# A change to a kernel

A Trainium2 kernel in raw Bass. Each change is traced through the code before it is run; then its result is given, and at the end why.

## The inputs

From the reference program:

~~~python
kernel_name = 'mk_seq_postln_d1_jaxref_r4_9fa705'
~~~

The reference program's inputs, by name, type and shape:

~~~text
L0_attn_x: float32 [8, 1024, 256]
L0_attn_w_qkv: float32 [768, 256]
L0_attn_b_qkv: float32 [768]
L0_attn_w_lepe: float32 [256, 1, 3]
L0_attn_b_lepe: float32 [256]
L0_ffn_k0: bool [512, 1024]
L0_ffn_k1: bool [1024, 1024]
L0_ffn_k2: bool [1024, 256]
L0_ffn_s0: float32 []
L0_ffn_s1: float32 []
L0_ffn_s2: float32 []
~~~

## The kernel

This version passes the check below. Parts that the changes do not touch are left out, as marked.

~~~python
from contextlib import ExitStack
import numpy as np
import concourse.bass as bass
from concourse import mybir
ALU = mybir.AluOpType
ACT = mybir.ActivationFunctionType
AXIS_XY = mybir.AxisListType.XY
AXIS_X = mybir.AxisListType.X
F32 = mybir.dt.float32
I32 = mybir.dt.int32
F16 = mybir.dt.float16
U8 = mybir.dt.uint8
P = 128
NB, N, C = 8, 1024, 256
H, D = 16, 16
F = 1024
T = N // P
KC = C // P
KF = F // P
PAIRS = H // 2
STEPS = NB * PAIRS * T
BATCH = PAIRS * T
RING = 4
V_RING = 3
HALVES = 5
LEAD = 4
BUFFERS = 3
PARTS = 2
ROWS = P // 2
STACK = 3 * D
LIMIT_SCALE = 2.0 ** 12
MAX_ONES = 2.0 ** 15
LIMIT_INPUT = 2.0 ** 14
LEAST_INPUT = 1e-20
EPS = 1e-5
H_SCALE = 2.0 ** 11
Y0_SCALE = 2.0 ** 6
Y1_SCALE = 2.0 ** -4
ELU_OPS, ROTATE_OPS, SPLIT_OPS = 4, 6, 6
SIDE_OPS = ELU_OPS + ROTATE_OPS + SPLIT_OPS
SCALE_OPS = (2, 5)
BOUND_OPS = (2, 3)
PART_OPS = 3 * KC
LEPE_OPS = 14
MAX_LOAD = 16 * 2 * PARTS
LN_OPS = T
LOAD = 16 * 8
O_ROWS_STEP, RECIPROCAL_STEP, MAX_ROWS_STEP = 2, 3, 5
Q_AT = 6
V_AT = {1: (46, 47, 48, 49)}
K_AT, SCALE_AT = {1: 22}, ({}, {1: 28})
STATS_AT = {**{6 + t // 2: (0, t) for t in range(0, T, 2)}, 27: (1, 4), 29: (1, 6), 59: (1, 0), 61: (1, 2)}
MOMENTS_AT = {10: 0, 31: 1}
NORMALISE_AT = ({13: 0, 14: 2, 15: 4, 16: 6}, {37 + t: t for t in range(T)})
COPY_V_AT = {3: (0, 1, 2, 3, 4, 5), 1: (7,), 5: (7,)}
WEIGHTS_AT = tuple(s for s in range(10, BATCH) if s % T in (1, 4, 5, 6, 7) and not 22 <= s <= 26)[:2 * KF + KF // 2]
INPUT_MAXIMA_AT, BOUND_AT = 55, 59
def k_at(c):
    return K_AT.get(c, 28)
def spacing(c):
    return 1 if c == 1 else 2
def v_at(c):
    return V_AT.get(c, (46, 51, 52, 53))
def scale_at(c, which):
    return SCALE_AT[which].get(c, (15, 40)[which])
def pieces_of(unit):
    return [(unit, part) for part in range(2 if unit[0] in ("L1", "L2") else 1)]
def proj_units(c, which):
    return [("proj", c, 2 * which + ct, half) for ct in range(2) for half in range(2)]
def hT_units(m, th):
    return [("hT", m, th, kc) for kc in range(KC)]
def hidden_units(layer, m, th, us=range(KF)):
    return [(layer, m, th, u) for u in us]
def out_units(m, th):
    return [("L2", m, th, i) for i in range(2)]
def v_units(c):
    return [("V", c, i) for i in range(4)]
START_UNITS = [*proj_units(0, 0), *proj_units(0, 1), ("scale", 0, 0), ("scale", 0, 1), *v_units(0),
               ("bound", 0), ("bound", 1)]
TAIL = NB - 1
WARM_UP = 14
LATE_UNITS = [("L1", TAIL - 1, 1, KF - 1), *out_units(TAIL - 1, 1)]
END_UNITS = [*LATE_UNITS, *hT_units(TAIL, 0), *hT_units(TAIL, 1),
             *hidden_units("L0", TAIL, 0), *hidden_units("L1", TAIL, 0), *hidden_units("L0", TAIL, 1),
             *out_units(TAIL, 0), *hidden_units("L1", TAIL, 1), *out_units(TAIL, 1)]
def dealt():
    at = {s: [] for s in range(STEPS)}
    def deal(step, units, a_step=1):
        for i, piece in enumerate(piece for u in units for piece in pieces_of(u)):
            at[step + i // a_step].append(piece)
    for c in range(1, NB):
        b = (c - 1) * BATCH
        for i, unit in enumerate(proj_units(c, 0)):
            deal(b + Q_AT + spacing(c) * i, [unit])
        deal(b + scale_at(c, 0), [("scale", c, 0)])
        for i, unit in enumerate(proj_units(c, 1)):
            deal(b + k_at(c) + spacing(c) * i, [unit])
        deal(b + scale_at(c, 1), [("scale", c, 1)])
        for step, unit in zip(v_at(c), v_units(c)):
            deal(b + step, [unit])
        if c + 1 < NB:
            deal(b + BOUND_AT, [("bound", c + 1)])
    for m in range(NB - 1):
        b = (m + 1) * BATCH
        deal(b + 19, hT_units(m, 0), 2)
        deal(b + 20, hT_units(m, 1), 2)
        deal(b + 22, hidden_units("L0", m, 0), 2)
        if m < TAIL - 1:
            deal(b + 26, hidden_units("L1", m, 0, range(1)))
            for i, piece in enumerate(piece for u in hidden_units("L1", m, 0, range(1, 3)) for piece in pieces_of(u)):
                at[b + 29 + 2 * i].append(piece)
            deal(b + 36, hidden_units("L1", m, 0, range(3, KF)))
            deal(b + 47, hidden_units("L0", m, 1), 2)
            deal(b + 54, out_units(m, 0))
            deal(b + 58, hidden_units("L1", m, 1, range(6)))
            for i, piece in enumerate(piece for u in hidden_units("L1", m, 1, range(6, KF)) for piece in pieces_of(u)):
                at[b + 71 + 2 * i].append(piece)
            deal(b + 79, out_units(m, 1))
        else:
            deal(b + 26, hidden_units("L1", m, 0))
            deal(b + 42, hidden_units("L0", m, 1), 2)
            deal(b + 46, out_units(m, 0))
            deal(b + 50, hidden_units("L1", m, 1, range(KF - 1)))
    for pieces in at.values():
        pieces.sort(key=lambda piece: piece[0][0] not in ("scale", "bound"))
    return at
DEALT = dealt()
def ends_unit(piece):
    return piece == pieces_of(piece[0])[-1]
def done_in(s):
    return [u for u, part in DEALT[s] if ends_unit((u, part))]
def early_products(s):
    if DEALT[s] or s == 0:
        return []
    if s % 2 == 1:
        return [2 * s - 2] if (s - 1) % T != 0 else []
    return [2 * s - 4 + len(early_products(s - 1))]
def products_behind(s):
    return range(2 * s - 4 + len(early_products(s - 1)) + len(early_products(s)), 2 * s) if s > 0 else ()
def own_units(s):
    n, kt = divmod(s, T)
    units = []
    if kt == O_ROWS_STEP and n > 0:
        units.append(("O rows", n - 1))
    if kt == MAX_ROWS_STEP and n + 1 < NB * PAIRS:
        units.append(("max rows", n + 1))
    return units
HIDDEN = ("hT", "L0", "L1")
READERS = {"S": ("scores", "scores"), "T": ("scores_T", "scores_T"), "proj": ("act", "act"),
           "hT": ("act", "dve"), "L0": ("act", "dve"), "L1": ("act", "dve"), "L2": ("dve", "dve"), "V": ("dve", "dve"),
           "O rows": ("act", "act"), "max rows": ("dve", "dve"), "scale": ("dve", "dve"), "bound": ("dve", "dve")}
def program_order():
    for u in START_UNITS:
        yield u, True, True, True
    for v in range(T + LEAD):
        if v == T + 1:
            yield ("max rows", 0), True, True, True
        for h in range(2):
            for half in range(2):
                yield ("S", v, h, half), True, True, True
    for s in range(STEPS):
        for i in range(4):
            if i == (1 if s % 2 == 1 else 0):
                for u in own_units(s):
                    yield u, True, True, True
                for u, part in DEALT[s]:
                    yield u, part == 0, ends_unit((u, part)), False
                for _ in early_products(s):
                    yield PV, False, False, False
            if s + T + LEAD < STEPS:
                yield ("S", s + T + LEAD, i % 2, i // 2), True, True, True
            yield ("T", s, 1 - i % 2, i // 2), True, True, True
            if i == s % 2:
                for u in done_in(s):
                    yield u, False, False, True
            if i == 1 and s % 2 == 0:
                for _ in products_behind(s):
                    yield PV, False, False, False
    for u in [("O rows", NB * PAIRS - 1), *END_UNITS]:
        yield u, True, True, True
PV = ("PV",)
WRITING = {"S": 0.25, "T": 0.25, "PV": 0.45, "O rows": 0.15, "max rows": 0.15, "scale": 0.1, "bound": 0.1}
DENSE_WRITING = 1.4
READING = {"scores": 0.62, "scores_T": 0.48, "act": 0.65, "dve": 0.65}
class Units:
    BANKS = 7
    def __init__(self, psum, full, free):
        self.psum, self.full, self.free = psum, full, free
        self.bank, self.before, self.nth_full, self.nth_free = {}, {}, {}, {}
        self.hi = {}
        full_count, free_count, user, waited = {}, {}, {}, {}
        pending, taken, free_at, engine_at, now = {}, set(), {}, {}, 0.0
        for u, takes, ends, read in program_order():
            if takes:
                self.bank[u] = min((bank for bank in range(self.BANKS) if bank not in taken),
                                   key=lambda bank: (free_at.get(bank, 0.0), bank))
                now = max(now, free_at.get(self.bank[u], 0.0))
                taken.add(self.bank[u])
                pending[u] = user.get(self.bank[u])
                user[self.bank[u]] = u
            if takes or ends or not read:
                now += WRITING.get(u[0], DENSE_WRITING)
            if ends:
                first, last = READERS[u[0]]
                full_count[first] = full_count.get(first, 0) + 1
                free_count[last] = free_count.get(last, 0) + 1
                self.nth_full[u], self.nth_free[u] = full_count[first], free_count[last]
                if u[0] in HIDDEN:
                    self.hi[u] = len(self.hi) + 1
            if read:
                done = now
                for reader in dict.fromkeys(READERS[u[0]]):
                    engine = "act" if reader in ("act", "scores_T") else "dve"
                    done = engine_at[engine] = max(done, engine_at.get(engine, 0.0)) + READING[reader]
                free_at[self.bank[u]] = done
                taken.remove(self.bank[u])
        for u, takes, ends, read in program_order():
            if takes:
                self.before[u] = None
                before = pending[u]
                if before is not None:
                    e, n = READERS[before[0]][1], self.nth_free[before]
                    if n > waited.get(e, 0):
                        self.before[u] = (e, n)
                        waited[e] = n
    def out(self, unit):
        return self.psum[:, self.bank[unit], :]
    def full_sem(self, unit):
        return self.full[READERS[unit[0]][0]]
    def free_sem(self, unit):
        return self.free[READERS[unit[0]][1]]
    def wait_free(self, eng, unit):
        if self.before[unit] is not None:
            e, n = self.before[unit]
            eng.wait_ge(self.free[e], n)
    def wait_full(self, eng, unit):
        eng.wait_ge(self.full_sem(unit), self.nth_full[unit])
    def wait_read(self, eng, unit):
        eng.wait_ge(self.free_sem(unit), self.nth_free[unit])
def wait(eng, sem, value):
    if value > 0:
        eng.wait_ge(sem, value)
def build(nc, x, xT, wT, b_qk, b_v, w_lepe, b_lepe, cos, sin, k0, k1, k2, s0, s1, s2, out):
    with ExitStack() as ctx:
        def sb(name, shape, dt):
            return ctx.enter_context(nc.sbuf_tensor(name, shape, dt))
        def sem(name):
            return ctx.enter_context(nc.semaphore(name))
        q_scratch = nc.dram_tensor("q_scratch", [NB, PARTS, 2, P, N], F16)
        k_scratch = nc.dram_tensor("k_scratch", [NB, PARTS, 2, P, N], F16)
# ... lines 251 to 259 left out
        w0 = sb("w0", [P, KC, F], F16)
        w1 = sb("w1", [P, KF, F], F16)
        w2 = sb("w2", [P, KF, C], F16)
        rope = sb("rope", [P, 2, N], F32)
        cos_sb, sin_sb = rope[:, 0], rope[:, 1]
        work = sb("work", [P, 4, N], F32)
        parts = sb("parts", [P, PARTS, N], F16)
        hT = sb("hT", [P, 2, KC, N], F16)
        h0T = sb("h0T", [P, 2, KF, N // 2], F16)
        h1T = sb("h1T", [P, 2, KF, N // 2], F16)
        o_sb = sb("o_sb", [P, 512], F32)
        lepe_rows = sb("lepe_rows", [P, 5, C], F32)
# ... lines 272 to 274 left out
        sums = sb("sums", [P, 2], F32)
# ... lines 276 to 307 left out
        def work_of(c, which):
            return work_k if which == 1 and c <= 1 else work[:]
        def rows_of(m):
            return rows[m % BUFFERS]
        def parts_of(t, n):
            return t[:].rearrange("p k n -> p (k n)").bitcast(F16).rearrange("p (k a n) -> p k a n", a=PARTS, n=n)
        x_staged = work[:, 0:KC]
        xT_parts, wT_parts = parts_of(xT_sb, N), parts_of(wT_sb, 3 * C)
        k0_u8 = stage0[:, 0:2 * KC * F].rearrange("p (k n) -> p k n", n=F)
        k2_u8 = stage0[:, 2 * KC * F:2 * KC * F + KF * C].rearrange("p (k n) -> p k n", n=C)
        k1_u8 = stage1[:, 0:KF * F].rearrange("p (k n) -> p k n", n=F)
        unit_banks = ctx.enter_context(nc.psum_tensor("unit_banks", [P, Units.BANKS, 512], F32))
        def bounds_done(c):
            return BOUND_OPS[0] + c * BOUND_OPS[1]
        o_bank = ctx.enter_context(nc.psum_tensor("o_bank", [P, 512], F32))
        unit_full = {"scores": sem("scores_full"), "scores_T": sem("scores_T_full"),
                     "act": sem("unit_full_for_act"), "dve": sem("unit_full_for_dve")}
        unit_free = {"scores": sem("scores_read"), "scores_T": sem("scores_T_read"),
                     "act": sem("unit_read_by_act"), "dve": sem("unit_read_by_dve")}
        w_q_loaded = sem("w_q_loaded")
        w_kv_loaded = sem("w_kv_loaded")
        bias_loaded = sem("bias_loaded")
        rows_loaded = sem("rows_loaded")
        start_hi = sem("start_hi")
        start_split = sem("start_split")
        start_rotated = sem("start_rotated")
        start_written = [sem(f"start_written_{i}") for i in range(2)]
        k_loaded = sem("k_loaded")
        s_loaded = sem("s_loaded")
        xT_loaded = sem("xT_loaded")
        x_loaded = sem("x_loaded")
        stack_loaded = [sem(f"stack_loaded{i}") for i in range(RING)]
        max_loaded = sem("max_loaded")
        edges_loaded = sem("edges_loaded")
        scratch_written = sem("scratch_written")
        out_stored = sem("out_stored")
        pool_setup = sem("pool_setup")
        dve_setup = sem("dve_setup")
        weights_ready = sem("weights_ready")
        max_joined = sem("max_joined")
        max_split = sem("max_split")
        sums_joined = sem("sums_joined")
        scale_made = sem("scale_made")
        in_max_taken = sem("in_max_taken")
        in_bound_joined = sem("in_bound_joined")
        bound_made = sem("bound_made")
        w_parts_made = sem("w_parts_made")
        x_parts_made = sem("x_parts_made")
        exp_scale_taken = sem("exp_scale_taken")
        pv_done = sem("pv_done")
        o_copied = sem("o_copied")
        v_copied = sem("v_copied")
        reciprocal_done = sem("reciprocal_done")
        attn_written = sem("attn_written")
        sum_ready = sem("sum_ready")
        lepe_done = sem("lepe_done")
        elu_done = sem("elu_done")
        split_done = sem("split_done")
        ln_stats = [sem(f"ln_stats{i}") for i in range(2)]
        ln_moments_made = [sem(f"ln_moments_made{i}") for i in range(2)]
        ln_powered = [sem(f"ln_powered{i}") for i in range(2)]
        ln_scale = [sem(f"ln_scale{i}") for i in range(2)]
        ln_done = [sem(f"ln_done{i}") for i in range(2)]
        tail_done = [sem(f"tail_normalised_by_dve{i}") for i in range(2)]
        hi_ready = sem("hi_ready")
        units = Units(unit_banks, unit_full, unit_free)
        block = ctx.enter_context(nc.Block())
        q_rows = q_scratch.ap().rearrange("b t c (i h) n -> b (t c i) (h n)", h=H)
        k_rows = k_scratch.ap().rearrange("b t c (i h) n -> b (t c i) (h n)", h=H)
        def rotate(combine, w, step):
            step(combine(w[:, 1], w[:, 2], sin_sb, ALU.mult))
            step(combine(w[:, 3], w[:, 0], cos_sb, ALU.mult))
            step(combine(w[:, 3], w[:, 3], w[:, 1], ALU.subtract))
            step(combine(w[:, 1], w[:, 0], sin_sb, ALU.mult))
            step(combine(w[:, 2], w[:, 2], cos_sb, ALU.mult))
            step(combine(w[:, 1], w[:, 1], w[:, 2], ALU.add))
        def pair_of_attn(n):
            j = n % PAIRS
            return attn[:, :, 2 * D * j:2 * D * (j + 1)].rearrange("p t (h d) -> p t h d", d=D)
        def o_of_pair(n):
            return o_rows_sb[:].rearrange("p (g c) -> p g c", c=32)[:, :, 0:D]\
                .rearrange("p (t h) d -> p t h d", h=2)
        def rden_of_pair():
            return rden[:].rearrange("p (t h) -> p t h", h=2).unsqueeze(3).to_broadcast([P, T, 2, D])
        @block.sync
        def _(sp):
            def load_q_stack(n):
                b, j, r = n // PAIRS, n % PAIRS, n % RING
                for h in range(2):
                    cols = slice((2 * j + h) * N, (2 * j + h + 1) * N)
                    hi, lo_end, row = slice(0, D), 2 * D, h * ROWS
                    sp.dma_start(q_stack[row:row + lo_end, r], q_rows[b, 0:lo_end, cols]).then_inc(stack_loaded[r], 16)
                    sp.dma_start(q_stack[row + lo_end:row + STACK, r], q_rows[b, hi, cols]).then_inc(stack_loaded[r], 16)
            def load_k_stack(n):
                b, j, r = n // PAIRS, n % PAIRS, n % RING
                for h in range(2):
                    cols = slice((2 * j + h) * N, (2 * j + h + 1) * N)
                    hi, lo_end, row = slice(0, D), 2 * D, h * ROWS
                    sp.dma_start(k_stack[row:row + D, r], k_rows[b, hi, cols]).then_inc(stack_loaded[r], 16)
                    sp.dma_start(k_stack[row + D:row + STACK, r], k_rows[b, 0:lo_end, cols])\
                      .then_inc(stack_loaded[r], 16)
            def load_max(n):
                units.wait_read(sp, ("max rows", n))
                for h in range(2):
                    for p in range(PARTS):
                        row = h * ROWS + STACK + p
                        sp.dma_start(q_stack[row:row + 1, n % RING].rearrange("o (t q) -> o t q", q=P),
                                     max_rows[h * T:(h + 1) * T, p, :]).then_inc(max_loaded, 16)
            def load_edges(c):
                units.wait_read(sp, ("V", c, 3))
                sp.dma_start(v_ext[1:P, 0, :], v_ext[0:P - 1, T, :]).then_inc(edges_loaded, 16)
                sp.dma_start(v_ext[0:P - 1, T + 1, :], v_ext[1:P, 1, :]).then_inc(edges_loaded, 16)
            def load_freed_stack(n):
                if n + RING < NB * PAIRS:
                    units.wait_full(sp, ("T", n * T + T - 1, 0, 1))
                    wait(sp, scratch_written, (n + RING) // PAIRS * 64)
                    load_q_stack(n + RING)
                    load_k_stack(n + RING)
            def store_out(m):
                sp.wait_ge(ln_done[1], (m + 1) * T)
                sp.dma_start(out[m], rows_of(m)[:]).then_inc(out_stored, 16)
            def store_tiles(first, end, by_act, by_dve):
                sp.wait_ge(ln_done[1], (NB - 1) * T + by_act)
                wait(sp, tail_done[1], by_dve)
                sp.dma_start(out[NB - 1][:, first:end], rows_of(NB - 1)[:, first:end]).then_inc(out_stored, 16)
            sp.dma_start(wT_sb[:, :, 0:2 * P], wT[:, :, 0:2 * P]).then_inc(w_q_loaded, 16)
            sp.dma_start(xT_sb[:], xT[0]).then_inc(xT_loaded, 16)
            sp.dma_start(bias_qk[:], b_qk).then_inc(bias_loaded, 16)
            sp.dma_start(wT_sb[:, :, 2 * P:], wT[:, :, 2 * P:]).then_inc(w_kv_loaded, 16)
            for i, s in enumerate((s0, s1, s2)):
                sp.dma_start(s_in[:, i:i + 1], s.partition_broadcast(P)).then_inc(s_loaded, 16)
            sp.dma_start(rope[:, 0], cos).then_inc(rows_loaded, 16)
# ... lines 440 to 446 left out
            sp.dma_start(k2_u8, k2.rearrange("(k p) n -> p k n", p=P)).then_inc(k_loaded, 16)
            for i, half in enumerate((parts[:], parts_b)):
                sp.wait_ge(start_split, i + 1)
                sp.dma_start(q_scratch.ap()[0, :, i].rearrange("t p n -> p t n"), half).then_inc(start_written[i], 16)
# ... lines 451 to 482 left out
            sp.wait_ge(out_stored, 16 * (NB + 2))
        @block.tensor
        def _(pe):
            def scores(v, h, half):
                r, t, row = v // T % RING, v % T, h * ROWS
                unit = ("S", v, h, half)
                units.wait_free(pe, unit)
                nc.tensor.matmul(units.out(unit), q_stack[row:row + STACK, r, t * P:(t + 1) * P],
                                 k_stack[row:row + STACK, r, half * 512:(half + 1) * 512],
                                 start=True, stop=True).then_inc(units.full_sem(unit), 1)
            def scores_T(s, h, half):
                r, kt = s // T % RING, s % T
                row, end = h * ROWS, h * ROWS + STACK + PARTS
                unit = ("T", s, h, half)
                units.wait_free(pe, unit)
                nc.tensor.matmul(units.out(unit), k_stack[row:end, r, kt * P:(kt + 1) * P],
                                 q_stack[row:end, r, half * 512:(half + 1) * 512],
                                 start=True, stop=True).then_inc(units.full_sem(unit), 1)
            def score_tiles(s, i):
                if s + T + LEAD < STEPS:
                    scores(s + T + LEAD, i % 2, i // 2)
                scores_T(s, 1 - i % 2, i // 2)
            def head_bounds(unit):
                _, c, w = unit
                pe.wait_ge(dve_setup, 3)
                pe.wait_ge(sums_joined, 2 * c + w + 1)
                units.wait_free(pe, unit)
                bank, total = units.out(unit), sums[:, w:w + 1]
                nc.tensor.matmul(bank[:, 0:1], same_head[:], total, start=True, stop=True, skip_group_check=True)
                nc.tensor.matmul(bank[:, 1:1 + H], total.to_broadcast([P, P]), head_mask[:], start=True, stop=True,
                                 skip_group_check=True).then_inc(units.full_sem(unit), 1)
            def weighted_v(x):
                s, half = divmod(x, 2)
                n, kt = divmod(s, T)
                if kt == 0 and half == 0:
                    pe.wait_ge(v_copied, n + 1)
                    wait(pe, o_copied, n)
                units.wait_read(pe, ("T", s, 0, half))
                for parity in range(2):
                    for h in range(2):
                        g = 2 * parity + h
                        p = probs[:, 2 * (x % HALVES) + h].rearrange("p (b f q) -> p b f q", f=2, q=P)
                        o = o_bank[32 * g:32 * g + 32, half * 256:(half + 1) * 256].rearrange("p (b q) -> p b q", q=P)
                        done = nc.tensor.matmul(o, v_pair[:, n % V_RING, kt, h, :], p[:, :, parity, :],
                                                start=kt == 0 and half == 0, stop=kt == T - 1, skip_group_check=True)
                done.then_inc(pv_done, 1)
            def max_rows_T(unit):
                pe.wait_ge(max_joined, unit[1] + 1)
                units.wait_free(pe, unit)
                nc.tensor.transpose(units.out(unit)[0:2 * T, 0:P], max_both[:], ident[:]).then_inc(units.full_sem(unit), 1)
            def o_rows(unit):
                pe.wait_ge(o_copied, unit[1] + 1)
                units.wait_free(pe, unit)
                for blk in range(4):
                    done = nc.tensor.transpose(units.out(unit)[:, blk * P:(blk + 1) * P],
                                               o_sb[:, blk * P:(blk + 1) * P], ident[:])
                done.then_inc(units.full_sem(unit), 1)
            def products(c, out, w, x, kc, w_moving=False):
                if c == 0:
                    terms = [(wT_sb[:, kc, w], xT_sb[:, kc, x])]
                else:
                    terms = [(wT_parts[:, kc, a, w], xT_parts[:, kc, b, x]) for a, b in ((0, 0), (0, 1), (1, 0))]
                for i, (ws, xs) in enumerate(terms):
                    kept, moved = (xs, ws) if w_moving else (ws, xs)
                    done = nc.tensor.matmul(out, kept, moved, start=kc == 0 and i == 0,
                                            stop=kc == KC - 1 and i == len(terms) - 1)
                return done
            def project(unit):
                _, c, ct, half = unit
                if c == 0:
                    pe.wait_ge(xT_loaded, 16)
                elif ct % 2 == 0 and half == 0:
                    pe.wait_ge(w_parts_made, PART_OPS)
                    pe.wait_ge(x_parts_made, c * PART_OPS)
# ... lines 557 to 559 left out
                for kc in range(KC):
                    done = products(c, units.out(unit), slice(ct * P, (ct + 1) * P), slice(half * 512, (half + 1) * 512), kc)
                done.then_inc(units.full_sem(unit), 1)
            def project_v(unit):
                _, c, i = unit
                units.wait_free(pe, unit)
                for t in range(2):
                    col = (2 * i + t) * P
                    for kc in range(KC):
                        done = products(c, units.out(unit)[:, t * C:(t + 1) * C], slice(2 * C, 3 * C), slice(col, col + P),
                                        kc, w_moving=True)
                done.then_inc(units.full_sem(unit), 1)
            def input_bound(unit):
                _, c = unit
                pe.wait_ge(in_bound_joined, c + 1)
                units.wait_free(pe, unit)
                nc.tensor.matmul(units.out(unit)[:, 0:1], in_bound[:, min(c, 1):min(c, 1) + 1].to_broadcast([P, P]),
                                 ln_consts[:, 0, 3:4], start=True, stop=True).then_inc(units.full_sem(unit), 1)
            def transpose_h(unit):
                _, m, th, kc = unit
                if m == TAIL and th == 1:
                    pe.wait_ge(tail_done[0], T // 2)
                else:
                    pe.wait_ge(ln_done[0], m * T + T // 2 * (th + 1))
                units.wait_free(pe, unit)
                for t in range(4):
                    done = nc.tensor.transpose(units.out(unit)[:, t * P:(t + 1) * P],
                                               rows_of(m)[:, 4 * th + t, kc * P:(kc + 1) * P], ident[:])
                done.then_inc(units.full_sem(unit), 1)
            def hidden(unit, part):
                layer, m, th, u = unit
                tiles = KC if layer == "L0" else KF
                if part == 0:
                    units.wait_free(pe, unit)
                    if u == 0 and layer == "L0":
                        units.wait_read(pe, ("hT", m, th, KC - 1))
                for k in range(tiles) if layer == "L0" else range(4 * part, 4 * part + 4):
                    if u == 0 and layer == "L1":
                        units.wait_read(pe, ("L0", m, th, k))
                    for i in range(2):
                        if layer == "L0":
                            w, a = w0[:, k, u * P:(u + 1) * P], hT[:, i, k, th * 512:(th + 1) * 512]
                        else:
                            w, a = w1[:, k, u * P:(u + 1) * P], h0T[:, i, k, :]
                        done = nc.tensor.matmul(units.out(unit), w, a, start=k == 0 and i == 0,
                                                stop=k == tiles - 1 and i == 1)
                if k == tiles - 1:
                    done.then_inc(units.full_sem(unit), 1)
            def ffn_out(unit, t):
                _, m, th, i = unit
                if t == 0:
                    units.wait_free(pe, unit)
                for k in range(KF):
                    if t == 0 and i == 0:
                        units.wait_read(pe, ("L1", m, th, k))
                    for a in range(2):
                        done = nc.tensor.matmul(units.out(unit)[:, t * C:(t + 1) * C],
                                                h1T[:, a, k, (2 * i + t) * P:(2 * i + t + 1) * P],
                                                w2[:, k, :], start=k == 0 and a == 0, stop=k == KF - 1 and a == 1)
                if t == 1:
                    done.then_inc(units.full_sem(unit), 1)
            def dense(unit, part):
                if unit[0] == "proj":
                    project(unit)
                elif unit[0] == "V":
                    project_v(unit)
                elif unit[0] == "scale":
                    head_bounds(unit)
                elif unit[0] == "bound":
                    input_bound(unit)
                elif unit[0] == "hT":
                    transpose_h(unit)
                elif unit[0] == "L2":
                    ffn_out(unit, part)
                else:
                    hidden(unit, part)
            def wait_stack(v):
                if v < STEPS and v % T == 0:
                    pe.wait_ge(stack_loaded[v // T % RING], (v // T // RING + 1) * LOAD)
            pe.wait_ge(pool_setup, 4)
            for _ in range(WARM_UP):
                nc.tensor.transpose(o_bank[:, 0:P], ident[:], ident[:])
            pe.wait_ge(w_q_loaded, 16)
            for unit in START_UNITS:
                dense(unit, 0)
            for v in range(T + LEAD):
                wait_stack(v)
                if v == T + 1:
                    max_rows_T(("max rows", 0))
                for h in range(2):
                    for half in range(2):
                        scores(v, h, half)
            for s in range(STEPS):
                n, kt = divmod(s, T)
                if kt == 0:
                    pe.wait_ge(max_loaded, (n + 1) * MAX_LOAD)
                wait_stack(s + T + LEAD)
                for i in range(4):
                    if i == (1 if s % 2 == 1 else 0):
                        for unit in own_units(s):
                            if unit[0] == "O rows":
                                o_rows(unit)
                            else:
                                max_rows_T(unit)
                        for unit, part in DEALT[s]:
                            dense(unit, part)
                        for x in early_products(s):
                            weighted_v(x)
# ... lines 668 to 674 left out
            for unit in END_UNITS:
                for _, part in pieces_of(unit):
                    dense(unit, part)
        @block.scalar
        def _(act):
            def exp_probs(s, i):
                n, h, half = s // T, 1 - i % 2, i // 2
                x = 2 * s + half
                unit = ("T", s, h, half)
                units.wait_full(act, unit)
                if h == 1:
                    wait(act, pv_done, x - HALVES + 1)
                nc.scalar.activation(probs[:, 2 * (x % HALVES) + h], units.out(unit), ACT.Exp,
                                     scale=exp_regs[2 * (n % PAIRS) + h]).then_inc(units.free_sem(unit), 1)
            def copy_o(n):
                act.wait_ge(pv_done, 2 * (n + 1) * T)
                nc.scalar.activation(o_sb[:], o_bank[:], ACT.Copy).then_inc(o_copied, 1)
            def copy_o_rows(n):
                unit = ("O rows", n)
                units.wait_full(act, unit)
                wait(act, attn_written, n)
                nc.scalar.activation(o_rows_sb[:], units.out(unit), ACT.Copy).then_inc(units.free_sem(unit), 1)
            def copy_v(n):
                j = n % PAIRS
                if j == 0:
                    units.wait_read(act, ("V", n // PAIRS, 3))
                wait(act, pv_done, 2 * (n - V_RING + 1) * T)
                nc.scalar.activation(v_pair[:, n % V_RING, :, :, 0:D],
                                     v_ext[:, 1:T + 1, 2 * D * j:2 * D * (j + 1)]
                                     .rearrange("p t (h d) -> p t h d", d=D), ACT.Copy).then_inc(v_copied, 1)
            def elu_inputs(unit):
# ... lines 706 to 708 left out
                if ct % 2 == 0 and half == 0:
                    if c == 1:
                        act.wait_ge(start_split, 4)
                    elif c > 1:
                        act.wait_ge(split_done, (2 * (c - 1) + which) * SIDE_OPS)
                exp_out, relu_out = (work_of(c, which)[:, 2 * (ct % 2) + i, half * 512:(half + 1) * 512] for i in range(2))
# ... lines 715 to 722 left out
            exp_regs = [act.alloc_register(f"exp_scale_{h}") for h in range(H)]
            def load_exp_scales(c, first, end):
                if first == 0:
                    units.wait_read(act, ("scale", c, 1))
                for h in range(first, end):
                    done = act.reg_load(exp_regs[h], exp_scales[0:1, h:h + 1].bitcast(I32))
                if end == H:
                    done.then_inc(exp_scale_taken, 1)
            def high_part(unit):
                units.wait_full(act, unit)
                if unit[0] == "hT":
                    _, m, th, kc = unit
                    done = nc.scalar.activation(hT[:, 0, kc, th * 512:(th + 1) * 512], units.out(unit), ACT.Copy,
                                                scale=H_SCALE)
                else:
                    dst = h0T if unit[0] == "L0" else h1T
                    done = nc.scalar.activation(dst[:, 0, unit[3], :], units.out(unit), ACT.Relu)
                done.then_inc(hi_ready, 1)
            def weights(i):
                if i == 0:
                    act.wait_ge(weights_ready, 12)
                if i < 2 * KF:
                    k, cols = i // 2, slice(i % 2 * 512, (i % 2 + 1) * 512)
                    nc.scalar.activation(w1[:, k, cols], k1_u8[:, k, cols], ACT.Identity, bias=s_work[:, 2:3],
                                         scale=s_work[:, 1:2])
                else:
                    k = slice(2 * (i - 2 * KF), 2 * (i - 2 * KF) + 2)
                    nc.scalar.activation(w2[:, k], k2_u8[:, k], ACT.Copy, bias=-1.0, scale=2.0)
            def normalise(m, which, t):
                if t == 0:
                    act.wait_ge(ln_scale[which], m + 1)
                elif (m, which, t) == (NB - 1, 1, T // 2):
                    act.wait_ge(ln_scale[which], m + 2)
                elif (m, which, t) == (NB - 1, 1, T // 2 + 2):
                    act.wait_ge(ln_scale[which], m + 3)
                r = rows_of(m)
                nc.scalar.activation(r[:, t, :], r[:, t, :], ACT.Identity, bias=shift[:, which, t:t + 1],
                                     scale=rstd[:, which, t:t + 1]).then_inc(ln_done[which], 1)
            act.wait_ge(bias_loaded, 16)
            for unit in START_UNITS:
                if unit[0] == "proj":
                    elu_inputs(unit)
            for which, w in enumerate((work[:], work_of(0, 1))):
                act.wait_ge(scale_made, SCALE_OPS[which])
                for c, (src, dst) in enumerate(((w[:, 3], parts[:]), (w[:, 1], parts_b))):
                    act.wait_ge(start_rotated, 6 * which + 3 + 3 * c)
                    if which == 1:
                        act.wait_ge(start_written[c], 16)
                    nc.scalar.activation(dst[:, 0], src, ACT.Copy, scale=in_scale[:, which:which + 1]).then_inc(start_hi, 1)
            for i, half in enumerate((parts[:], parts_b)):
                act.wait_ge(start_split, 3 + i)
                act.dma_start(k_scratch.ap()[0, :, i].rearrange("t p n -> p t n"), half).then_inc(start_written[i], 16)
# ... lines 775 to 779 left out
            def side_work(s):
                n, kt = divmod(s, T)
                b, j, i = s // BATCH, n % PAIRS, s % BATCH
                if kt == 0 and n > 0:
                    copy_o(n - 1)
                if n > 0 and j in COPY_V_AT.get(kt, ()):
                    ahead = {1: 1, 5: 2}[kt] if j == PAIRS - 1 else 2
                    if n + ahead < NB * PAIRS:
                        copy_v(n + ahead)
# ... lines 789 to 799 left out
            for s in range(STEPS):
                n, kt = divmod(s, T)
                for tile in range(4):
                    if tile == s % 2:
                        if kt == O_ROWS_STEP and n > 0:
                            copy_o_rows(n - 1)
                        for unit in done_in(s):
                            if unit[0] == "proj":
                                elu_inputs(unit)
                            elif unit[0] in HIDDEN:
                                high_part(unit)
                    exp_probs(s, tile)
# ... lines 812 to 830 left out
        def _(dve):
            freed = []
            def free(unit, done):
                freed.append(unit)
                done.then_inc(units.free_sem(unit), 1)
            def row_max(v, h, half):
                unit, t = ("S", v, h, half), v % T
                units.wait_full(dve, unit)
                nc.vector.reduce_max(maxima[:, v // T % 2, h * T + t, half:half + 1], units.out(unit), AXIS_X)\
                  .then_inc(units.free_sem(unit), 1)
            def join_maxima(n):
                units.wait_read(dve, ("S", n * T + T - 1, 1, 1))
                nc.vector.reduce_max(max_both[:], maxima[:, n % 2], AXIS_X).then_inc(max_joined, 1)
            def reciprocal_o(n):
                units.wait_read(dve, ("O rows", n))
                wait(dve, attn_written, n)
                o = o_rows_sb[:].rearrange("p (g c) -> p g c", c=32)
                nc.vector.reciprocal(rden[:], o[:, :, D]).then_inc(reciprocal_done, 1)
            def split_max_rows(n):
                unit = ("max rows", n)
                units.wait_full(dve, unit)
                wait(dve, max_loaded, n * MAX_LOAD)
                m = units.out(unit)[0:2 * T, 0:P]
                nc.vector.tensor_scalar(max_rows[:, 0], m, -1.0 / MAX_ONES, None, ALU.mult).then_inc(max_split, 1)
                dve.wait_ge(max_split, n + 1)
                free(unit, nc.vector.scalar_tensor_tensor(max_rows[:, 1], m, -1.0 / MAX_ONES, max_rows[:, 0], ALU.mult,
                                                          ALU.subtract))
            def elu(c, ct):
                units.wait_read(dve, ("proj", c, ct, 1))
                w, col = work_of(c, ct // 2), 2 * (ct % 2)
                nc.vector.scalar_tensor_tensor(w[:, col], w[:, col], 1.0, w[:, col + 1], ALU.min, ALU.add)\
                  .then_inc(elu_done, 1)
            def join_sums(c, w):
                units.wait_read(dve, ("proj", c, 2 * w + 1, 1))
                nc.vector.reduce_sum(sums[:, w:w + 1], relu_sum[:, 2 * w:2 * w + 2, :], AXIS_XY).then_inc(sums_joined, 1)
# ... lines 866 to 888 left out
            def low_part(unit):
                dve.wait_ge(hi_ready, units.hi[unit])
                s = units.out(unit)
                if unit[0] == "hT":
                    _, m, th, kc = unit
                    hi, lo = (hT[:, i, kc, th * 512:(th + 1) * 512] for i in range(2))
                    free(unit, nc.vector.scalar_tensor_tensor(lo, s, H_SCALE, hi, ALU.mult, ALU.subtract))
                else:
                    dst, u = h0T if unit[0] == "L0" else h1T, unit[3]
                    free(unit, nc.vector.scalar_tensor_tensor(dst[:, 1, u, :], s, 0.0, dst[:, 0, u, :], ALU.max,
                                                              ALU.subtract))
# ... lines 900 to 912 left out
            def input_max(c, i):
                if i == 0:
                    dve.wait_ge(xT_loaded, (c + 1) * 16)
                half = slice(i % 2 * 512, (i % 2 + 1) * 512)
                nc.vector.reduce_max(in_max[:, i:i + 1], x_staged[:, i // 2, half], AXIS_X, apply_absolute_value=True)\
                  .then_inc(in_max_taken, 1)
                if i == 3:
                    dve.wait_ge(in_max_taken, 4 * c)
                    nc.vector.reduce_max(in_bound[:, 1:2], in_max[:], AXIS_X).then_inc(in_bound_joined, 1)
            def weight_max():
                dve.wait_ge(w_q_loaded, 16)
                dve.wait_ge(w_kv_loaded, 16)
                nc.vector.reduce_max(in_bound[:, 0:1], wT_sb[:], AXIS_XY, apply_absolute_value=True).then_inc(in_bound_joined, 1)
            def make_bound(unit):
                _, c = unit
# ... lines 928 to 941 left out
            def ffn_residual(unit):
                _, m, th, i = unit
                units.wait_full(dve, unit)
                t = 4 * th + 2 * i
                h = rows_of(m)[:, t:t + 2, :]
                free(unit, nc.vector.scalar_tensor_tensor(h, units.out(unit).rearrange("p (t c) -> p t c", c=C),
                                                          out_scale, h, ALU.mult, ALU.add))
            def dense(unit):
                if unit[0] == "V":
                    v_out(unit)
                elif unit[0] == "L2":
                    ffn_residual(unit)
                elif unit[0] == "scale":
                    make_scale(unit)
                elif unit[0] == "bound":
                    make_bound(unit)
                elif unit[0] in HIDDEN:
                    low_part(unit)
            def ln_stats_of(m, which, t):
                nc.vector.bn_stats(stats[:, which, t, :], rows_of(m)[:, t, :]).then_inc(ln_stats[which], 1)
            def ln_moments(m, which, first=0, end=T):
                dve.wait_ge(ln_stats[which], m * LN_OPS + end)
                for t in range(first, end):
                    nc.vector.bn_aggr(moments[:, which, t, :], stats[:, which, t, :]).then_inc(ln_moments_made[which], 1)
            def low_start(which, w):
                scale = in_scale[:, which:which + 1]
                for c, (src, dst) in enumerate(((w[:, 3], parts[:]), (w[:, 1], parts_b))):
                    dve.wait_ge(start_hi, 2 * which + c + 1)
                    nc.vector.scalar_tensor_tensor(dst[:, 1], src, scale, dst[:, 0], ALU.mult, ALU.subtract)\
                      .then_inc(start_split, 1)
# ... lines 972 to 980 left out
            def then(ins):
                steps[0] += 1
                ins.then_inc(weights_ready, 1)
                dve.wait_ge(weights_ready, steps[0])
            def first_weights(kc):
                if kc == 0:
                    dve.wait_ge(k_loaded, 3 * 16)
                then(nc.vector.tensor_tensor(w0[:, kc], k0_u8[:, kc], k0_u8[:, KC + kc], ALU.subtract))
# ... lines 989 to 1006 left out
            def rotated(ins):
                ops[0] += 1
                ins.then_inc(start_rotated, 1)
                if ops[0] in (2, 4):
                    elu(0, 1 + ops[0] // 2)
                if ops[0] == 4:
                    join_sums(0, 1)
                dve.wait_ge(start_rotated, ops[0])
# ... lines 1015 to 1084 left out
            def tiles(half):
                return range(half * T // 2, (half + 1) * T // 2)
            def normalise(which, t):
                nc.vector.tensor_scalar(r[:, t, :], r[:, t, :], rstd[:, which, t:t + 1], shift[:, which, t:t + 1],
                                        ALU.mult, ALU.add).then_inc(tail_done[which], 1)
# ... lines 1090 to 1131 left out
        def _(pool):
            combine = nc.gpsimd.tensor_tensor
            sides = [0]
            def side_step(ins):
                sides[0] += 1
                ins.then_inc(split_done, 1)
                pool.wait_ge(split_done, sides[0])
            def elu(c, which):
                w = work_of(c, which)
                for i in range(2):
                    units.wait_read(pool, ("proj", c, 2 * which + i, 1))
                    side_step(nc.gpsimd.tensor_scalar(w[:, 2 * i], w[:, 2 * i], 1.0, None, ALU.min))
                    side_step(combine(w[:, 2 * i], w[:, 2 * i], w[:, 2 * i + 1], ALU.add))
            def rotate_side(c, which):
                rotate(combine, work_of(c, which), side_step)
            def split(c, which):
# ... lines 1148 to 1152 left out
                for i, (o, rest) in enumerate(((w[:, 3], w[:, 0]), (w[:, 1], w[:, 0]))):
# ... lines 1154 to 1157 left out
                    pool.dma_start(scratch.ap()[c, :, i].rearrange("t p n -> p t n"), parts[:])\
                        .then_inc(scratch_written, 16)
            def split_parts(tiles, parts, scale, n, made, first):
                one, w = ln_consts[:, 0, 3:4], lepe_tmp[:].rearrange("p t c -> p (t c)")[:, 0:n]
                steps = [step for kc in range(KC)
                         for step in ((w, tiles[:, kc], scale.to_broadcast([P, n]), ALU.mult),
                                      (parts[:, kc, 0], w, one.to_broadcast([P, n]), ALU.mult),
                                      (parts[:, kc, 1], w, parts[:, kc, 0], ALU.subtract))]
                for i, (o, a, b, op) in enumerate(steps):
                    combine(o, a, b, op).then_inc(made, 1)
                    pool.wait_ge(made, first + i + 1)
            def split_x(c):
                pool.wait_ge(bound_made, bounds_done(c))
                units.wait_full(pool, ("V", c - 1, 3))
                split_parts(x_staged, xT_parts, part_scale[:, 1:2], N, x_parts_made, (c - 1) * PART_OPS)
            def split_w():
                pool.wait_ge(bound_made, bounds_done(0))
                units.wait_full(pool, START_UNITS[-1])
                split_parts(wT_sb, wT_parts, part_scale[:, 0:1], 3 * C, w_parts_made, 0)
            def normalise_o(n):
                units.wait_read(pool, ("O rows", n))
                pool.wait_ge(reciprocal_done, n + 1)
                if n % PAIRS == 0:
                    wait(pool, sum_ready, n // PAIRS)
                combine(pair_of_attn(n), o_of_pair(n), rden_of_pair(), ALU.mult).then_inc(attn_written, 1)
            def lepe(b, first, end):
                if first == 0:
                    pool.wait_ge(x_loaded, b * 16 + 16)
# ... lines 1186 to 1200 left out
            def add_attention(m):
                pool.wait_ge(attn_written, (m + 1) * PAIRS)
                r = rows_of(m)
                combine(r[:], attn[:], r[:], ALU.add).then_inc(sum_ready, 1)
            def ln_scales(m, which, first=0, end=T):
                tiles = slice(first, end)
                pool.wait_ge(ln_moments_made[which], m * T + end)
# ... lines 1208 to 1218 left out
            def load_x(b):
                wait(pool, out_stored, (b - BUFFERS + 1) * 16)
                pool.dma_start(rows_of(b)[:], x[b]).then_inc(x_loaded, 16)
# ... lines 1222 to 1285 left out
def kernel(**inputs):
# ... lines 1287 to 1317 left out
    for name, a in arrays.items():
        a = np.ascontiguousarray(a)
        fed[f"in_{name}"] = a
        aps[name] = nc.dram_tensor(f"in_{name}", list(a.shape), mybir.dt.from_np(a.dtype), kind="ExternalInput").ap()
    aps["out"] = nc.dram_tensor("out_0", [NB, P, T, C], F32, kind="ExternalOutput").ap()
# ... lines 1323 to 1326 left out
~~~

## The check

Each version is built for the chip and then run in the instruction-level simulator with its race detector on. The run must end, and the outputs must be finite and agree with the reference within bounds. A version can fail by a data race, a semaphore race, a deadlock, NaN or inf, wrong values, a read of memory that it has not written, or a refusal by the build. The simulator fills memory that was never written with NaN and refuses most reads of bytes that still belong to an earlier tile.

## Change 1, to the kernel above

~~~diff
--- before.py
+++ after.py
@@ -63,7 +63,14 @@
     return V_AT.get(c, (46, 51, 52, 53))
 def scale_at(c, which):
     return SCALE_AT[which].get(c, (15, 40)[which])
+def in_pair(unit):
+    return unit[0] == "L1" and unit[1] < NB - 1 and not (unit[1:3] == (NB - 2, 1) and unit[3] >= KF - 2)
+def units_of(piece):
+    unit = piece[0]
+    return [unit, unit[:3] + (unit[3] + 1,)] if in_pair(unit) else [unit]
 def pieces_of(unit):
+    if in_pair(unit):
+        return [(unit, part) for part in range(4)] if unit[3] % 2 == 0 else []
     return [(unit, part) for part in range(2 if unit[0] in ("L1", "L2") else 1)]
 def proj_units(c, which):
     return [("proj", c, 2 * which + ct, half) for ct in range(2) for half in range(2)]
@@ -88,6 +95,9 @@
     def deal(step, units, a_step=1):
         for i, piece in enumerate(piece for u in units for piece in pieces_of(u)):
             at[step + i // a_step].append(piece)
+    def deal_at(b, places, units):
+        for place, piece in zip(places, (piece for u in units for piece in pieces_of(u))):
+            at[b + place].append(piece)
     for c in range(1, NB):
         b = (c - 1) * BATCH
         for i, unit in enumerate(proj_units(c, 0)):
@@ -106,15 +116,10 @@
         deal(b + 20, hT_units(m, 1), 2)
         deal(b + 22, hidden_units("L0", m, 0), 2)
         if m < TAIL - 1:
-            deal(b + 26, hidden_units("L1", m, 0, range(1)))
-            for i, piece in enumerate(piece for u in hidden_units("L1", m, 0, range(1, 3)) for piece in pieces_of(u)):
-                at[b + 29 + 2 * i].append(piece)
-            deal(b + 36, hidden_units("L1", m, 0, range(3, KF)))
+            deal_at(b, (26, 27, 29, 31, 33, *range(35, 46)), hidden_units("L1", m, 0))
             deal(b + 47, hidden_units("L0", m, 1), 2)
             deal(b + 54, out_units(m, 0))
-            deal(b + 58, hidden_units("L1", m, 1, range(6)))
-            for i, piece in enumerate(piece for u in hidden_units("L1", m, 1, range(6, KF)) for piece in pieces_of(u)):
-                at[b + 71 + 2 * i].append(piece)
+            deal_at(b, (*range(58, 70), 71, 73, 75, 77), hidden_units("L1", m, 1))
             deal(b + 79, out_units(m, 1))
         else:
             deal(b + 26, hidden_units("L1", m, 0))
@@ -128,7 +133,7 @@
 def ends_unit(piece):
     return piece == pieces_of(piece[0])[-1]
 def done_in(s):
-    return [u for u, part in DEALT[s] if ends_unit((u, part))]
+    return [u for piece in DEALT[s] if ends_unit(piece) for u in units_of(piece)]
 def early_products(s):
     if DEALT[s] or s == 0:
         return []
@@ -163,8 +168,9 @@
             if i == (1 if s % 2 == 1 else 0):
                 for u in own_units(s):
                     yield u, True, True, True
-                for u, part in DEALT[s]:
-                    yield u, part == 0, ends_unit((u, part)), False
+                for piece in DEALT[s]:
+                    for u in units_of(piece):
+                        yield u, piece[1] == 0, ends_unit(piece), False
                 for _ in early_products(s):
                     yield PV, False, False, False
             if s + T + LEAD < STEPS:
@@ -180,7 +186,7 @@
         yield u, True, True, True
 PV = ("PV",)
 WRITING = {"S": 0.25, "T": 0.25, "PV": 0.45, "O rows": 0.15, "max rows": 0.15, "scale": 0.1, "bound": 0.1}
-DENSE_WRITING = 1.4
+DENSE_WRITING, SHARED_WRITING = 1.4, 0.9
 READING = {"scores": 0.62, "scores_T": 0.48, "act": 0.65, "dve": 0.65}
 class Units:
     BANKS = 7
@@ -199,12 +205,14 @@
                 pending[u] = user.get(self.bank[u])
                 user[self.bank[u]] = u
             if takes or ends or not read:
-                now += WRITING.get(u[0], DENSE_WRITING)
+                now += WRITING.get(u[0], SHARED_WRITING if in_pair(u) else DENSE_WRITING)
             if ends:
                 first, last = READERS[u[0]]
                 full_count[first] = full_count.get(first, 0) + 1
                 free_count[last] = free_count.get(last, 0) + 1
                 self.nth_full[u], self.nth_free[u] = full_count[first], free_count[last]
+                if in_pair(u) and u[3] % 2 == 1:
+                    self.nth_full[u[:3] + (u[3] - 1,)] = self.nth_full[u]
                 if u[0] in HIDDEN:
                     self.hi[u] = len(self.hi) + 1
             if read:
@@ -605,6 +613,24 @@
                                                 stop=k == tiles - 1 and i == 1)
                 if k == tiles - 1:
                     done.then_inc(units.full_sem(unit), 1)
+            def hidden_pair(first, second, part):
+                _, m, th, u = first
+                phase, quarter = divmod(part, 2)
+                if part == 0:
+                    units.wait_free(pe, first)
+                    units.wait_free(pe, second)
+                for k in range(4 * quarter, 4 * quarter + 4):
+                    if u == 0 and phase == 0:
+                        units.wait_read(pe, ("L0", m, th, k))
+                    for i in range(2):
+                        for side in range(2):
+                            unit = second if side != phase else first
+                            r = slice(ROWS * side, ROWS * (side + 1))
+                            done = nc.tensor.matmul(units.out(unit), w1[r, k, unit[3] * P:(unit[3] + 1) * P], h0T[r, i, k, :],
+                                                    start=phase == 0 and k == 0 and i == 0,
+                                                    stop=phase == 1 and k == KF - 1 and i == 1, skip_group_check=True)
+                            if phase == 1 and k == KF - 1 and i == 1:
+                                done.then_inc(units.full_sem(unit), 1)
             def ffn_out(unit, t):
                 _, m, th, i = unit
                 if t == 0:
@@ -631,6 +657,8 @@
                     transpose_h(unit)
                 elif unit[0] == "L2":
                     ffn_out(unit, part)
+                elif in_pair(unit):
+                    hidden_pair(*units_of((unit, part)), part)
                 else:
                     hidden(unit, part)
             def wait_stack(v):
~~~

### Trace

1. Hunks in order.
- `in_pair`, `units_of`, `pieces_of`: L1 units of m = 0..6, except (6,1,6) and (6,1,7), become even/odd pairs. The even unit carries four pieces, the odd unit none.
- `deal_at`: the L1 pieces of m < 6 go to explicit steps.
- `done_in`, `program_order`: each paired piece stands for two units.
- `SHARED_WRITING`: a time estimate used only to choose banks.
- `Units.__init__`: `nth_full` of the even unit is raised to that of the odd one.
- `hidden_pair` and the branch in `dense`: 64-row matmuls into two of the seven unit banks, reading `w1` and `h0T` and incrementing `unit_full["act"]`.

2. Does every piece get a step? For th = 0, eight units make four pairs of four pieces, 16 in all. The places are 26, 27, 29, 31, 33 and `range(35, 46)`, which is 5 + 11 = 16. For th = 1, `range(58, 70)` plus 71, 73, 75, 77 is 12 + 4 = 16. `zip` drops nothing. For m = 6, th = 0, `deal(b + 26, ...)` fills b+26..b+41 with 16 pieces. For th = 1, units 0..5 give 12 pieces and unit 6 gives two, so b+50..b+63; with b = 448 the last is 511, inside STEPS = 512. Unit 7 stays in `LATE_UNITS` with two ordinary parts.

3. Are the busy steps changed, which would move `early_products`? The old first list was u0 at 26, 27, u1 at 29, 31, u2 at 33, 35, and u3..u7 at 36..45. The old second list was 58..69 and 71, 73, 75, 77. The sets of steps are identical, so `DEALT[s]` is empty in the same steps and the PV schedule is unchanged.

4. Does each output receive the full contraction exactly once? The selector is `unit = second if side != phase else first`. Phase 0 sends rows 0-63 to first and rows 64-127 to second. Phase 1 sends rows 0-63 to second and rows 64-127 to first. `part` 0, 1, 2, 3 gives (phase, quarter) = (0,0), (0,1), (1,0), (1,1), with k = 0..3 then 4..7 and i = 0, 1. Each unit therefore accumulates both row halves over 8 k and both parts of h0T. The weight columns use `unit[3]`, so second takes u+1.

5. Accumulation flags: could a start be missing or repeated? `start=phase == 0 and k == 0 and i == 0` holds once for first (side 0) and once for second (side 1). Each writes all 512 columns and 128 partitions of its own bank, so by the Trainium skill's PSUM page the clear covers exactly that bank. Later matmuls add. The two open groups sit in different banks because both units are taken before either is read: `taken.add(self.bank[u])`.

6. Could two row tiles write one bank at once? Neighbours inside a piece alternate side 0 and side 1 into different banks. The roles swap only between part 1 and part 2. The closest case is pair 1: part 1 at step 35, part 2 at 36. Step 35 is odd, so the piece comes at i = 1; then `score_tiles` runs for i = 1, 2, 3, giving S with h = 1, 0, 1 and T with h = 0, 1, 0. Step 36 opens with part 2 at i = 0. Row group 64 last writes second in part 1, and then three 512-column score matmuls run on row group 64 before side 0 writes second. The tensor engine page states that matmuls start and end in program order; a later matmul on the same row group cannot stream along with the earlier one, so the earlier write has ended well before. For an even part 1, such as none in pair 0 (27 is odd) but step 60→61's neighbours, the swap for th = 1 pair 0 is 59→60, the same shape. For m = 6, part 1 falls on 27, 31, and so on, again odd.

7. Are both increments counted properly? At the last k and i, side 0 increments for second, then side 1 for first. The model numbers first n and second n+1, then sets `self.nth_full[u[:3] + (u[3] - 1,)] = self.nth_full[u]`. Both `high_part` waits therefore need n+1, which requires both matmuls. All increments of this semaphore come from PE in order, so the swapped order of the two does no harm. ScalarE and VectorE touch neither bank while PE is still writing it.

8. Reader order. `done_in` yields [first, second]; `self.hi` and `nth_free` are assigned in the same order by `yield u, piece[1] == 0, ends_unit(piece), False`. ScalarE walks `done_in(s)`, and `low_part` waits `units.hi[unit]`. The VectorE step loop is left out; `done_in` is the printed helper for it. Counts of L1 units are unchanged: each unit ends once.

9. Bank supply and deadlock. A pair holds two banks for up to about six steps, with S and T each holding one only until their modelled read, and one or two other dense units per step. That stays below seven, so `min(...)` has a candidate. PE waits only on users already passed as read. For a T reader of step s-1, x = 2s-1, `x - HALVES + 1` = 2s-5 products are needed; at even s, products up to 2s-4 were issued by step s-2. At odd s, T of step s half 0 needs 2s-4 and 2s-2 exist. The wait is met. `wait_free` for first then second follows the order in which `waited` was built.

10. Operand readiness. For u = 0, phase 0 covers k 0..7 over parts 0 and 1 with `units.wait_read(pe, ("L0", m, th, k))`, before any read of `h0T[r, i, k, :]`, both halves included. Later pairs follow on the same PE queue. Unit 1 is read within the same pair, behind the same waits. `w1` is filled by ScalarE at steps below 64; the first L1 is at step 90, and L0's high parts follow those writes on ScalarE, reaching PE through VectorE's free count.

11. Overwriting. L1 for th = 0 ends at step 45, L0 for th = 1 starts at 47; ScalarE writes `h0T` only after an L0 full increment, which follows the L1 matmuls on PE. For m = 6 the gap is 41 to 42 with the same PE order. `h1T` for th = 1 is first written at step 61, after L2 at 54..57.

12. Legality: K = 64 at start partitions 0 and 64 on both operands, fp16, 512 columns, one bank. The score matmuls already sit at rows 0 and 64. The unpaired (6,1,6) reaches `hidden` with parts 0 and 1, whose `u == 0` waits are not needed because pair 0 made them.

13. Forecast: no fault was found. The riskiest new access is phase 1's first write into the bank that the other row group accumulated into; it is closed by the separate steps for part 1 and part 2 in `deal_at`, with `score_tiles` between. The remaining doubt is how strictly the checker treats row tiles sharing a bank, and the left-out VectorE loop. The version should pass.

Verdict before the run: it passes the check (chance of passing: 83 in 100).

### Result

The version failed with a data race.

~~~text
PsumBankConflict: PSUM bank conflict (core 0): PE WRITE(unit_banks) and the earlier PE WRITE(unit_banks) both use PSUM bank 3, partitions 0-31, and nothing orders them: the earlier instruction is PE instruction #13963 and engine PE is only synchronized with PE instructions through #13945. PSUM collision: two Tensor Engine matmuls from different row tiles (stationary operands at SBUF partitions 64 and 0, tiling mode 64x128) write the same PSUM bank quadrant (partitions 0-127 and 0-127) without ordering. The PE array runs different row tiles of one tiling mode concurrently; on trn2 this is NRT error 1004 (PSUM_COLLISION) at 4 or more fp32 columns per matmul and silently wrong sums at 1-2 columns.
Prior Instruction I-21343 :  PE Matmult out=[dt.float32@unit_banks_set+1536:[[3584, 128], [1, 512]]] in=[dt.float16@h0T_set+531968:[[8192, 64], [1, 512]], dt.float16@w1_set+531840:[[8192, 64], [1, 128]]] start_tensor_calc=False stop_tensor_calc=False tile_size=(64, 128) tile_position=(64, 0) 
Current Instruction I-21351 :  PE Matmult wait:S[max_loaded]>=4096 out=[dt.float32@unit_banks_set+1536:[[3584, 128], [1, 512]]] in=[dt.float16@h0T_set:[[8192, 64], [1, 512]], dt.float16@w1_set+384:[[8192, 64], [1, 128]]] start_tensor_calc=False stop_tensor_calc=False tile_size=(64, 128) tile_position=(0, 0) 
~~~

## Trying a fix

Both writes go to bank 3. The prior one, at SBUF partition 64, has `w1` offset 524288 + 7·1024 + 384: unit 3, k = 7, the end of part 1. The current one, at partition 0, has offset 384: unit 3, k = 0, part 2. Its wait, 4096 = 64·64, places it at step 504, so part 1 ran at 503. `second if side != phase else first` swaps the row tiles there. Between them come only three `scores_T`, since `scores` ends after step 499; no wait reaches #13963, and queue order does not order row tiles. Steps 507 to 508 repeat it. Trace step 6 counted on six score matmuls. The repair must make part 2 wait for part 1's completion; doing so inside `hidden_pair` covers every pair, whatever the schedule.

~~~diff
--- before.py
+++ after.py
@@ -379,4 +379,5 @@
         tail_done = [sem(f"tail_normalised_by_dve{i}") for i in range(2)]
         hi_ready = sem("hi_ready")
+        half_summed = sem("half_summed")
         units = Units(unit_banks, unit_full, unit_free)
         block = ctx.enter_context(nc.Block())
@@ -620,4 +621,6 @@
                     units.wait_free(pe, first)
                     units.wait_free(pe, second)
+                elif part == 2:
+                    pe.wait_ge(half_summed, ((2 * m + th) * KF + u) // 2 + 1)
                 for k in range(4 * quarter, 4 * quarter + 4):
                     if u == 0 and phase == 0:
@@ -632,4 +635,6 @@
                             if phase == 1 and k == KF - 1 and i == 1:
                                 done.then_inc(units.full_sem(unit), 1)
+                if part == 1:
+                    done.then_inc(half_summed, 1)
             def ffn_out(unit, t):
                 _, m, th, i = unit
~~~

The last matmul of part 1 now increments `half_summed`, and part 2 waits for that pair's count before either side swaps banks. Matmuls complete in order, so the one increment covers both sides. Pairs run by m, th and u, so the counts rise from 1 to 55 without gaps, and the wait follows its increment on PE, so it cannot deadlock. Remaining risks are one more semaphore and a second fault in the unreached steps after 504. Chance of passing: 88 in 100.

The patched version passed the check.

The run confirms that a completion wait before part 2 closes the conflict and that no second fault was hidden behind it; the patched version was not run on a chip. The patch cures the fault by real order. It gives up any overlap of part 2 with the end of part 1, also at swaps that reported nothing. No run tested steps 507 to 508 alone. No other unit changes row tile within its bank: `hidden` uses all 128 rows, and each score unit is a single matmul. The end of the tensor loop, lines 668 to 674, is left out; that only three `scores_T` come between the two writes is read from `program_order`.

## Why change 1 failed

By the Trainium skill's PSUM page, software must keep different row tiles from writing one bank at the same time. Before the change `hidden` used all 128 rows, so an L1 bank never changed row tile. Earlier swaps were likely ordered by waits on reused score banks. Chip harm is unclear: a `scores_T` between uses the tile at 64, and matmuls end in program order, yet a true collision gives error 1004.

The trace in hindsight. Step 6 found the kind of swap and closed it wrongly: "three 512-column score matmuls run on row group 64 before side 0 writes second". That was counted at step 35 and carried to all swaps. After step 503's part 1, of the three T matmuls only the one at i = 2 uses the row tile at 64. More basically, intervening issue was taken as synchronisation, while `hidden_pair` waited on nothing between part 1 and part 2; the patched version waits there. Step 13 repeats the false closure ("with `score_tiles` between"); it named the doubt about row tiles sharing a bank but gave it little weight.

Step 5's flag reasoning holds, but distinct banks inside a phase do not cover the change of row tile between phases.

To carry over. When matmuls from different row tiles of one tiling mode write one bank and quadrant of PSUM, look at each change of row tile for a wait, direct or through another engine, or an explicit drain, that covers the completion of the earlier write. Check it also at the last steps, where the surrounding matmuls and their waits run out.
